# A change to a kernel

A Trainium2 kernel in raw Bass. Each change is traced through the code before it is run; then its result is given, and at the end why.

## The inputs

From the reference program:

~~~python
kernel_name = 'mk_gnn_preln_d2_gnn_r32_a3cde5'
~~~

The reference program's inputs, by name, type and shape:

~~~text
x: float32 [3125, 128]
src: int32 [100000]
dst: int32 [100000]
edge_weight: float32 [100000]
L0_gnn_ln1_g: float32 [128]
L0_gnn_ln1_b: float32 [128]
L0_gnn_W_head: float32 [128, 128]
L0_gnn_W_tail: float32 [128, 128]
L0_gnn_W_ent: float32 [128, 128]
L0_gnn_attn: float32 [1, 8, 16]
L0_gnn_ln2_g: float32 [128]
L0_gnn_ln2_b: float32 [128]
L0_gnn_W_ff1: float32 [512, 128]
L0_gnn_b_ff1: float32 [512]
L0_gnn_W_ff2: float32 [128, 512]
L0_gnn_b_ff2: float32 [128]
L1_gnn_W0: float32 [128, 128]
L1_gnn_b0: float32 [128]
L1_gnn_W1: float32 [128, 128]
L1_gnn_b1: float32 [128]
L1_gnn_W2: float32 [128, 128]
L1_gnn_b2: float32 [128]
~~~

## The kernel

This version passes the check below. Parts that the changes do not touch are left out, as marked.

~~~python
from contextlib import ExitStack
import concourse.bass as bass
from concourse import mybir
F32 = mybir.dt.float32
BF16 = mybir.dt.bfloat16
I32 = mybir.dt.int32
ALU = mybir.AluOpType
ACT = mybir.ActivationFunctionType
AX = mybir.AxisListType
P = 128
N_NODES = 3125
N_EDGES = 100000
F = 128
BN = 125
NB = N_NODES // BN
HEADS, HD = 8, 16
D_FF = 4 * F
FFC = D_FF // P
HOPS, ALPHA, SLOPE, EPS = 5, 0.15, 0.2, 1e-5
LAYERS = 3
TILES = -(-N_EDGES // P)
CHUNKS = 16
ITEM_COUNT = N_EDGES // P + NB
G = 4
SLOTS = 4
PER_ITER = G * SLOTS
ITEMS = -(-ITEM_COUNT // PER_ITER) * PER_ITER
ITERS = ITEMS // PER_ITER
GROUPS = ITERS * SLOTS
CI = ITEMS // CHUNKS
L = CI * P
GB = -(-GROUPS // P)
KB = -(-ITEMS // P)
BANK = 512
BPB = BANK // F
BANKS = -(-NB // BPB)
BIG = 1e30
EVEN = BN // 16 * 16
EVEN_TILES = TILES // 16 * 16
PAD_ITEMS = ITEMS - ITEM_COUNT
FULL_ITERS = ITERS - PAD_ITEMS
assert PAD_ITEMS < CI and CI == ITERS
AHEAD = SLOTS - 1
TABLES = HOPS - 1
WN = 5
WINDOWS = N_NODES // WN
WPB = BN // WN
WIN_ITEM_COUNT = N_EDGES // P + WINDOWS
BG = 4
BSLOTS = SLOTS // 2
BUILD_HOPS = HOPS - 1
KW = -(-WIN_ITEM_COUNT // P)
WIN_ITEMS = KW * P
BUILD_ITERS = WIN_ITEMS // (BUILD_HOPS * BSLOTS * BG)
CELL = NB * WN
assert CELL == BN
ROW = P
WIN_SPARE = BSLOTS * BG
RING = 5
assert 1 < FULL_ITERS < BUILD_ITERS < ITERS and SLOTS == 2 * BSLOTS and BG * NB * WN <= BANK
assert WINDOWS * WN == N_NODES and WPB * WN == BN and BUILD_ITERS * BUILD_HOPS * BSLOTS * BG == WIN_ITEMS
NEXT_BANK = (5, 6, 5, 6, 7)
assert NB % RING == 0 and len(NEXT_BANK) == RING
KEY = 32
assert KEY > NB
ROUND = 1.5 * 2.0 ** 23
PROJ = [(q // 2 * BANKS + q % 2 * BPB, min(NB, q // 2 * BANKS + (BPB if q % 2 == 0 else BANKS))) for q in range(7)]
assert PROJ[0][0] == 0 and PROJ[-1][1] == NB and all(p[1] == q[0] for p, q in zip(PROJ, PROJ[1:])) and 2 * BPB - 1 == BANKS
SCANS = 4
EXP_PARTS = 3
RADIX_BITS = 6
RADIX = 1 << RADIX_BITS
SORT_PASSES = 2
assert N_NODES + BN < RADIX ** SORT_PASSES
W_SUMS = (NB + 1) * F
MASKS = 10
ON_PE = 2
PE_CHUNK = CHUNKS - ON_PE
SPLIT = 3
KEY_BASE = 0x3000
REP = 4
assert PER_ITER == CHUNKS and ITEMS % CHUNKS == 0 and CHUNKS * HEADS == P and NB * BN == N_NODES
assert W_SUMS + NB + 1 <= BANKS * BANK and BANKS < 8
def bank_buckets(k):
    return k * BPB, min(NB, (k + 1) * BPB)
PARTS = ((0, (BANKS + 1) // 2), ((BANKS + 1) // 2, BANKS))
def part_buckets(part):
    return part[0] * BPB, min(NB, part[1] * BPB)
def gnn_stack(nc, a, out):
    ctx = ExitStack()
    with ctx:
        def sb(name, shape, dt=F32):
            return ctx.enter_context(nc.sbuf_tensor(name, shape, dt))
        def sem(name):
            return ctx.enter_context(nc.semaphore(name))
        def dram(name, shape, dt=F32):
            return nc.dram_tensor(name, shape, dt, kind="Internal").ap()
        tab_he = dram("tab_he", (P * NB, 2 * F))
        edge_fe = dram("edge_fe", (P, ITEMS, F))
        tab_f = dram("tab_f", (P * NB, F))
        FIELDS = ("src", "dst", "edge_weight")
# ... lines 102 to 112 left out
        ps = ctx.enter_context(nc.psum_tensor("ps", [P, 8 * BANK], F32))
        def bank(k, n=BANK):
            return ps[:, k * BANK:k * BANK + n]
# ... lines 116 to 127 left out
        iota_bn = iota_p[:, 0:BN]
# ... lines 129 to 166 left out
        picks = sb("picks", [P, ON_PE, NB, P], BF16)
        src_row = sb("src_row", [P, ON_PE, P], BF16)
        node_key = sb("node_key", [P, NB, REP], BF16)
# ... lines 170 to 172 left out
        U = sb("U", [P, 3 * L])
# ... lines 174 to 176 left out
        KEY_MAIN = L - P
# ... lines 178 to 180 left out
        def part(n):
            at[0] += n
            assert at[0] <= 3 * L
            return U[:, at[0] - n:at[0]]
# ... lines 185 to 198 left out
        hot = hot_flat.rearrange("p (s g f) -> p s g f", s=SLOTS, g=G)
# ... lines 200 to 214 left out
        def sort_part(*shape):
            n = shape[0] if len(shape) == 1 else shape[0] * shape[1]
            sort_at[0] += n
            assert sort_at[0] <= 2 * NB * F
            v = U[:, sort_at[0] - n:sort_at[0]]
            return v if len(shape) == 1 else v.rearrange("p (t c) -> p t c", c=shape[1])
# ... lines 221 to 246 left out
        def gap_part(s_, j, n):
            gap_at[0] += s_ * j * n
            return gap_f[:, gap_at[0] - s_ * j * n:gap_at[0]].rearrange("p (s j n) -> p s j n", s=s_, j=j)
# ... lines 250 to 258 left out
        def cells_of(u):
            return ring[u][0:BN].rearrange("p (w n) -> p w n", n=ROW)[:, :, 0:CELL].rearrange(
                "p w (b d) -> p w b d", b=NB)
        turned_q = hot_flat[:, 0:RING * BN].rearrange("p (u n) -> p u n", n=BN)
        def split_of(b0, b1):
            return split_low[:, b0:b1] if b1 <= 16 else split_high[:, b0 - 16:b1 - 16]
        def rest_of(k):
            b0, b1 = bank_buckets(k)
            return rest[0:BN, k % SLOTS, 0:(b1 - b0) * F].rearrange("p (b f) -> p b f", f=F)
        src_keys = sem("src_keys")
        srcs_out = sem("srcs_out")
        src_row_in = [sem(f"src_row_in{t}") for t in range(ON_PE)]
        picks_made = [sem(f"picks_made{t}") for t in range(ON_PE)]
        picks_out = [sem(f"picks_out{t}") for t in range(ON_PE)]
# ... lines 273 to 279 left out
        gaps_ready = sem("gaps_ready")
        spots_ready = sem("spots_ready")
# ... lines 282 to 356 left out
        got = [sem(f"got{k}") for k in range(SLOTS)]
        got_first = [sem(f"got_first{k}") for k in range(SLOTS)]
        got_second = [sem(f"got_second{k}") for k in range(SLOTS)]
# ... lines 360 to 365 left out
        gcn_done = sem("gcn_done")
        msgs_ready = sem("msgs_ready")
        groups_done = sem("groups_done")
        step_link = sem("step_link")
# ... lines 370 to 393 left out
        ff1_out = sem("ff1_out")
        ff2_done = sem("ff2_done")
        ff2_out = sem("ff2_out")
        x_again = sem("x_again")
        x_used = sem("x_used")
        y_out = sem("y_out")
        def staged_before(s):
            return GROUPS + AHEAD + (s - 1) * GROUPS
        def got_at(s, r, k, r0):
            each = G if s == 0 else G - 2
            before = 0 if s == 0 else G * ITERS + (G - 2) * ITERS * (s - 1)
            if k < SLOTS - 1:
                return r * (16 * each) + 16 * (before + each)
            assert s == 0
            if r0 < FULL_ITERS:
                return r * (16 * each) + 16 * each
            return r * (16 * (each - 1)) + 16 * (FULL_ITERS + each - 1)
        def led_at(s, r):
            return r * 16 + 16 * (ITERS * (s - 1) + 1)
        def picked_before(s):
            return (s - 1) * ITERS
        def cut(*at):
            return list(zip(at[:-1], at[1:]))
        def msgs_before(s):
            return GROUPS + 1 + (GROUPS + s * GROUPS if s else 0)
        def msgs_of(s):
            return 1 if s else 2
        def item_of(r, k, ahead=0):
            return r * PER_ITER + (k + ahead) * G
        def win_item(s, r, u, j=0):
            return r * (BSLOTS * BG) + ((s - 1) * BUILD_ITERS * BSLOTS * BG + u * BG + j)
        def steps_before(s):
            return (s - 1) * BUILD_ITERS * BSLOTS
        WIN_COUNT_AT, WIN_GATHER_AT, WIN_ROWS_AT, WIN_TURN_AT, WIN_OUT_AT = 8, 14, 22, 26, 31
        KEY_LOAD_AT, KEY_AT, KEY_AT2 = 33, 38, 40
        KEY_PER_ITER = CHUNKS // 4
        WHY_BOUNDED = "a count of the NB bounds at or below the item"
        WHY_WINDOWS = "a window or a spare row after them"
        def buckets_of(pe, i):
            _, b = nc.values_load_multi_w_load_instructions(bucket_row[0:1, bass.ds(i, G)], engines=(pe.engine,),
                                                            min_val=0, max_val=NB,
                                                            skip_runtime_bounds_check_because=WHY_BOUNDED)
            return b
        def proj_view(q, col):
            k, n = q % 2 * BPB, PROJ[q][1] - PROJ[q][0]
            return ps[0:BN, k * BANK:(k + n) * BANK].rearrange("p (k n) -> p k n", n=BANK)[:, :, col * F:(col + 1) * F]
        def turned_rows(v):
            return ps[:, (4, 6, 0)[v] * BANK:(4, 6, 0)[v] * BANK + KB * P]
        def nodes_of(table):
            return table.rearrange("(b p) f -> p b f", p=BN)
        def rows_of(table):
            return table.rearrange("(p b) f -> p b f", p=P)
        LOADS = 3 + 3 + LAYERS + 6 + LAYERS
        block = ctx.enter_context(nc.Block())
        @block.sync
        def _(sp):
# ... lines 450 to 490 left out
            for t in range(ON_PE):
                sp.sem_inc(picks_out[t], 16)
            sp.wait_ge(table_ready, 1)
            sp.dma_start(rows_of(tab_he[:, 0:F]), na).then_inc(table_out, 16)
            sp.dma_start(rows_of(tab_he[:, F:2 * F]), x_sb).then_inc(table_out, 16)
            def load_src_row(r, t):
                sp.dma_start(src_row[:, t, :], item_src_d[bass.ds(r, 1), t, :].rearrange(
                    "o e -> (o e)").partition_broadcast(P)).then_inc(src_row_in[t], 16)
            sp.wait_ge(srcs_out, 16 * steps)
            for t in range(ON_PE):
                load_src_row(0, t)
            for r0, r1 in cut(0, WIN_OUT_AT, FULL_ITERS, ITERS):
                if r0 == WIN_OUT_AT:
                    sp.wait_ge(win_known, 1)
                    sp.dma_start(win_d.rearrange("(k p) -> p k", p=P), win_f[:, 0, :],
                                 allow_slow_non_contiguous=True).then_inc(win_out, 16)
                    sp.wait_ge(win_cols, 4)
                    for n in range(3):
                        sp.dma_start(cols_d[:, n * WIN_ITEMS:(n + 1) * WIN_ITEMS].rearrange("p (k e) -> p k e", e=P),
                                     win_to[n]).then_inc(win_out, 16)
                with sp.Fori(r0, r1) as r:
                    for k in range(SLOTS):
                        sp.wait_ge(got[k], got_at(0, r, k, r0))
                        sp.dma_start(edge_fe[:, bass.ds(item_of(r, k), G), :],
                                     ga_wide[:, k, :, F:2 * F]).then_inc(stored[k], 16)
                        if k % 2:
                            t = k // 2
                            sp.wait_ge(picks_made[t], r + 1)
                            sp.dma_start(picks_d[bass.ds(r, 1), t].rearrange("o p n -> (o p) n"),
                                         picks[:, t].rearrange("p b e -> p (b e)")).then_inc(picks_out[t], 16)
                            load_src_row(r + 1, t)
            sp.wait_ge(shares_ready, EXP_PARTS)
            for k in range(SLOTS):
                sp.wait_ge(stored[k], 16 * (ITERS + (k == SLOTS - 1)))
            with sp.Fori(0, ITERS) as r:
                for k in range(SLOTS):
                    sp.wait_ge(groups_done, r * SLOTS + (k + 1))
# ... lines 528 to 552 left out
            def load_bucket(u, q):
                sp.dma_start(ring[u], buckets_d[:, bass.ds(q, 1), :].rearrange("p q c -> p (q c)")
                             ).then_inc(adj_in[u], 16)
# ... lines 556 to 582 left out
        def _(pool):
# ... lines 584 to 592 left out
            pool.iota(step5[:], pattern=[[WN, WPB]], base=WN - 1, channel_multiplier=-1,
                      allow_small_or_imprecise_dtypes=True).then_inc(masks_set, 1)
            pool.iota(node_key_i, pattern=[[BN, NB], [0, REP]], base=KEY_BASE, channel_multiplier=1).then_inc(masks_set, 1)
            pool.iota(win_it[:], pattern=[[P, KW]], base=0, channel_multiplier=1,
                      allow_small_or_imprecise_dtypes=True).then_inc(masks_set, 1)
# ... lines 598 to 626 left out
            def gather_pass(before, table, to, r0=0, r1=ITERS):
                with pool.Fori(r0, r1) as r:
                    for k in range(SLOTS):
                        pool.wait_ge(staged, r * SLOTS + (before + k + 1))
                        pool.sem_inc(begun, 1)
                        if table is tab_he:
                            here = G - (k == SLOTS - 1 and r0 >= FULL_ITERS)
                        else:
                            here = G - (k == SLOTS - 1) * ON_PE
                        for j in range(here):
                            landed = got if table is tab_he else (got_first, got_second, got, got)[j]
                            pool.indirect_dma_start(
                                to[:, k, j, :], None, table,
                                bass.IndirectOffsetOnAxis(ap=stage[:, k, j:j + 1], axis=0)).then_inc(landed[k], 16)
            pool.wait_ge(table_out, 2 * 16)
            gather_pass(0, tab_he, ga_wide, 0, WIN_GATHER_AT)
            pool.wait_ge(win_known, 1)
            for k in range(KW):
                pool.indirect_dma_start(win_all[:, k, :].bitcast(I32), None, tiles,
                                        bass.IndirectOffsetOnAxis(ap=win_t[:, k:k + 1], axis=0)).then_inc(win_rows_in, 16)
            for r0, r1 in cut(WIN_GATHER_AT, FULL_ITERS, ITERS):
                gather_pass(0, tab_he, ga_wide, r0, r1)
            links = [0]
            def chain(ins):
                links[0] += 1
                ins.then_inc(pool_link, 1)
                pool.wait_ge(pool_link, links[0])
            g = nc.gpsimd
# ... lines 655 to 659 left out
            chain(g.tensor_tensor(win_same[:, 1:], win_same[:, 1:],
                                  ones[:, 0:1].to_broadcast([P, WIN_ITEMS - 1]), ALU.add))
            chain(g.iota(spare0, pattern=[[1, WIN_SPARE]], base=WINDOWS, channel_multiplier=0,
                         allow_small_or_imprecise_dtypes=True))
            spares = spare0.unsqueeze(1).to_broadcast([1, WIN_ITEMS // WIN_SPARE, WIN_SPARE])
            of_steps = [x_.rearrange("o (i s) -> o i s", s=WIN_SPARE) for x_ in (wrow[0:1], wtmp, target[:])]
            chain(g.tensor_tensor(of_steps[1], of_steps[0], spares, ALU.subtract))
# ... lines 667 to 675 left out
        def _(act):
            def std(n, part=(0, BANKS)):
                c0, c1 = part_buckets(part)
                act.wait_ge(var_ready, n)
                nc.scalar.activation(stat[0:BN, 2, c0:c1], stat[0:BN, 1, c0:c1], ACT.Sqrt).then_inc(std_ready, 1)
            def turn_out(n, part):
                for k in range(*part):
                    b0, b1 = bank_buckets(k)
                    act.wait_ge(turned, n * BANKS + k + 1)
                    nc.scalar.copy(hT[:, b0 * BN:b1 * BN], bank(k, (b1 - b0) * BN)).then_inc(turned_out, 1)
            def stage_group(r, k, ahead=0):
                to = (k + ahead) % SLOTS
                nc.scalar.copy(stage[:, to, :], src_it[:, bass.ds(item_of(r, k, ahead), G)]).then_inc(staged, 1)
            def load_picks(r, t):
                act.dma_start(picks[:, t].rearrange("p b e -> p (b e)"),
                              picks_d[bass.ds(r, 1), t].rearrange("o p n -> (o p) n")).then_inc(picks_in[t], 16)
            def make_spots(s, r, k):
                for j in range(G):
                    ins = nc.scalar.activation(hot[:, k, j, :], iota_bn, ACT.Abs, scale=-1.0,
                                               bias=dloc[:, bass.ds(r * PER_ITER + (k * G + j), 1)])
                ins.then_inc(gaps_ready, 1)
                act.wait_ge(gaps_ready, r * SLOTS + ((s - 1) * GROUPS + k + 1))
                flat = hot[:, k].rearrange("p g f -> p (g f)")
                nc.scalar.activation(flat, flat, ACT.Relu, scale=-1.0, bias=ones[:, 0:1]).then_inc(spots_ready, 1)
            def copy_rows(s, r, t):
                act.wait_ge(rows_gathered, r * ON_PE + (picked_before(s) * ON_PE + t + 1))
                nc.scalar.copy(ga[:, SLOTS - 1, G - ON_PE + t], bank(7, F)).then_inc(rows_copied, 1)
            def first_groups(s):
                for k in range(SLOTS):
                    act.wait_ge(groups_done, s * GROUPS + (k + 1))
                    stage_group(0, k)
                for t in range(ON_PE):
                    load_picks(0, t)
            def stage_pass(s):
                for r0, r1 in cut(0, ITERS - 1, ITERS):
                    with act.Fori(r0, r1) as r:
                        for k in range(SLOTS):
                            if r1 < ITERS:
                                act.wait_ge(groups_done, r * SLOTS + (SLOTS + s * GROUPS + k + 1))
                                stage_group(r + 1, k)
                                if k % 2 == 0:
                                    load_picks(r + 1, k // 2)
                            if k == 1:
                                copy_rows(s, r, 1)
                            if r1 < ITERS:
                                make_spots(s, r + 1, k)
                                if k == SLOTS - 1:
                                    copy_rows(s, r + 1, 0)
            def split_table(n):
                for k in range(BANKS):
                    b0, b1 = bank_buckets(k)
                    act.wait_ge(sums_out, n * BANKS + k + 1)
                    nc.scalar.copy(split_of(b0, b1)[0:BN, :, 0, :], na[0:BN, b0:b1]).then_inc(high_ready, 1)
                make_spots(n + 1, 0, 0)
                for k in range(BANKS):
                    b0, b1 = bank_buckets(k)
                    act.wait_ge(rest_ready, n * BANKS + k + 1)
                    nc.scalar.copy(split_of(b0, b1)[0:BN, :, 1, :], rest_of(k)).then_inc(mid_ready, 1)
            for p0, p1 in ((0, EVEN), (EVEN, BN)):
                act.dma_start(h0[p0:p1], nodes_of(a["x"])[p0:p1]).then_inc(x_in, 16)
            loads = [(w_raw[:, k, :], a[n]) for k, n in enumerate(("L0_gnn_W_head", "L0_gnn_W_tail", "L0_gnn_W_ent"))]
            loads += [(ff1_raw[:], a["L0_gnn_W_ff1"].rearrange("(c p) f -> p c f", p=P)),
                      (ff2_raw[:], a["L0_gnn_W_ff2"]),
# ... lines 739 to 766 left out
                "p (k n) -> p k n", n=BANK)[:, :, 0:BN * G]).then_inc(item_degs_out, 1)
            act.wait_ge(logs_ready, 1)
            nc.scalar.activation(log_deg[0:BN], log_deg[0:BN], ACT.Ln).then_inc(logs_ready, 1)
            def score_groups(r0, r1):
                with act.Fori(r0, r1) as r:
                    for k in range(SLOTS):
                        act.wait_ge(hot_turned, r * SLOTS + (k + 1))
                        nc.scalar.copy(hot_t[:, k % 2], bank(k % 2)[0:BN].rearrange("p (g e) -> p g e", g=G)
                                       ).then_inc(hot_t_out, 1)
                        act.wait_ge(scores_done, r * SLOTS + (SLOTS + k))
                        act.wait_ge(stored[(k + AHEAD) % SLOTS], r * 16 + 16)
                        stage_group(r, k, AHEAD)
            score_groups(0, WIN_TURN_AT)
            for n in range(4):
                act.wait_ge(win_turned, n + 1)
                nc.scalar.copy(win_to[n], ps[:, 4 * BANK:4 * BANK + WIN_ITEMS].rearrange("p (k e) -> p k e", e=P)
                               ).then_inc(win_cols, 1)
            for r0, r1 in cut(WIN_TURN_AT, *range(KEY_LOAD_AT, KEY_LOAD_AT + 5), ITERS):
                if r0 == KEY_LOAD_AT:
                    act.wait_ge(key_out, 16 * (P // CHUNKS))
                    act.wait_ge(win_out, 64)
                if KEY_LOAD_AT <= r0 < KEY_LOAD_AT + 4:
# ... lines 789 to 807 left out
            for n in range(EXP_PARTS):
                nc.scalar.activation(bw[:, n * w:(n + 1) * w], bw[:, n * w:(n + 1) * w], ACT.Ln,
                                     scale=1.0 / (1.0 - ALPHA)).then_inc(sum_logs_ready, 1)
            for n in range(EXP_PARTS):
                act.wait_ge(shifted, EXP_PARTS + n + 1)
# ... lines 813 to 818 left out
            for s in range(1, HOPS):
                b0, b1 = part_buckets(PARTS[1])
                act.wait_ge(sums_out, s * BANKS)
                act.dma_start(rows_of(tab_f)[:, b0:b1], na[:, b0:b1]).then_inc(table_out, 16)
                for t in range(ON_PE):
                    act.wait_ge(picks_out[t], 16 * (ITERS + 1))
                first_groups(s)
                split_table(s - 1)
                for k in range(1, SLOTS):
                    make_spots(s, 0, k)
                copy_rows(s, 0, 0)
                stage_pass(s)
                if s == 1:
                    act.wait_ge(var_ready, 4)
                    nc.scalar.activation(dinv[0:BN], dinv[0:BN], ACT.Sqrt).then_inc(std_ready, 1)
            act.wait_ge(groups_done, SLOTS + HOPS * GROUPS)
            for p0, p1 in ((0, EVEN), (EVEN, BN)):
                act.dma_start(x_sb[p0:p1], nodes_of(a["x"])[p0:p1]).then_inc(x_again, 16)
            std(5, PARTS[0])
# ... lines 838 to 854 left out
            for n in range(LAYERS):
                with act.Fori(0, NB // RING) as r:
                    for u in range(RING):
                        act.wait_ge(conv_scaled, r * RING + (n * NB + u + 1))
                        nc.scalar.activation(turned_q[:, u, :], turned_q[:, u, :],
                                             ACT.Relu if n < LAYERS - 1 else ACT.Identity,
                                             bias=b_gcn[:, n:n + 1]).then_inc(conv_out, 1)
        @block.tensor
        def _(pe):
            def clear(banks):
                for k in banks:
                    nc.tensor.matmul(bank(k), zeros[:, 0:P], zeros[:], start=True, stop=False, skip_group_check=True)
            def sum_pass(s):
                for r0, r1 in ((0, BUILD_ITERS), (BUILD_ITERS, ITERS)) if s else ((0, ITERS),):
                    sum_groups(s, r0, r1, s > 0 and r0 == 0)
            def gather_rows(s, r, t, building):
                if building:
                    pe.wait_ge(acc_ready, r * BSLOTS + (steps_before(s) + t + 1))
                else:
                    pe.wait_ge(rows_copied, r * ON_PE + (picked_before(s) * ON_PE + t))
                pe.wait_ge(picks_in[t], r * 16 + 16 * (picked_before(s) + 1))
                for b in range(NB):
                    for n in range(SPLIT):
                        mm = nc.tensor.matmul(bank(7, F), picks[0:BN, t, b, :],
                                              split_of(b, b + 1)[0:BN, 0, n, :],
                                              start=(b == 0 and n == 0), stop=(b == NB - 1 and n == SPLIT - 1))
                mm.then_inc(rows_gathered, 1)
            def sum_groups(s, r0, r1, building):
# ... lines 883 to 886 left out
                with pe.Fori(r0, r1) as r:
                    for k in range(SLOTS):
# ... lines 889 to 892 left out
                            pe.wait_ge(prod_ready, r * BSLOTS + (steps_before(s) + u + 1))
                            pe.wait_ge(rows_copied, r * ON_PE + (picked_before(s) * ON_PE + u + 1))
                            for j in range(BG):
                                mm = nc.tensor.matmul(ps[:, 7 * BANK + j * CELL:7 * BANK + (j + 1) * CELL],
                                                      hot_p[:, u, j, :], prod[:, u, j, :], start=True, stop=True)
                            mm.then_inc(cell_sums, 1)
                        buckets = buckets_of(pe, item_of(r, k))
                        m = msgs_of(s)
                        if s:
                            pe.wait_ge(spots_ready, r * SLOTS + ((s - 1) * GROUPS + k + 1))
                        pe.wait_ge(msgs_ready, r * (m * SLOTS) + (msgs_before(s) + m * (k + 1)))
                        for j, b in enumerate(buckets):
                            if s == 1:
                                nc.tensor.matmul(ps[0:BN, bass.ds(b + W_SUMS, 1)], hot[:, k, j, :],
                                                 w_it[:, bass.ds(r * PER_ITER + (k * G + j), 1)],
                                                 start=False, stop=False, skip_group_check=True)
                            mm = nc.tensor.matmul(ps[0:BN, bass.ds(b * F, F)], hot[:, k, j, :], ga[:, k, j, :],
                                                  start=False, stop=False, skip_group_check=True)
                        mm.then_inc(groups_done, 1)
            def turn(n, rows_, part):
                pe.wait_ge(h_ready, len(PARTS) * n + PARTS.index(part) + 1)
                for k in range(*part):
                    b0, b1 = bank_buckets(k)
                    for b in range(b0, b1):
                        t = nc.tensor.transpose(bank(k)[:, (b - b0) * BN:(b - b0 + 1) * BN], rows_[0:BN, b, :],
                                                ident[0:BN, 0:BN])
                    t.then_inc(turned, 1)
# ... lines 920 to 971 left out
            for kb in range(GB):
                with pe.Fori(0, min(per_block, ITERS - kb * per_block)) as r:
                    for k in range(SLOTS):
                        pe.wait_ge(hots_ready, r * SLOTS + (kb * per_block * SLOTS + k + 1))
# ... lines 976 to 980 left out
            for k in range(GB * G):
                mm = nc.tensor.matmul(small[0:BN, 0:NB], item_deg[:, k // G, :, k % G], grp_hot[:, k, :],
                                      start=(k == 0), stop=(k == GB * G - 1))
            mm.then_inc(degs_ready, 1)
            pe.wait_ge(scaled, 1)
            pe.wait_ge(bucket_in, 16)
            def score_groups(r0, r1):
                with pe.Fori(r0, r1) as r:
                    for k in range(SLOTS):
                        pe.wait_ge(msgs_ready, r * SLOTS + (k + 1))
                        for j in range(G):
                            t = nc.tensor.transpose(bank(k % 2)[0:BN, j * P:(j + 1) * P], hot[:, k, j, :], ident[:])
                        t.then_inc(hot_turned, 1)
                        buckets = buckets_of(pe, item_of(r, k))
                        pe.wait_ge(hot_t_out, r * SLOTS + (k + 1))
                        pe.wait_ge(scores_done, r * SLOTS + (SLOTS + k - 1))
                        for j, b in enumerate(buckets):
                            mm = nc.tensor.matmul(bank(2 + k % 2)[:, j * F:(j + 1) * F], hot_t[:, k % 2, j, :],
                                                  nb_pad[0:BN, bass.ds(b, 1), :].rearrange("p b f -> p (b f)"),
                                                  start=True, stop=True)
                        mm.then_inc(tails_ready, 1)
            score_groups(0, WIN_COUNT_AT)
            pe.wait_ge(win_counted, 1)
            half = -(-NB // 2)
            nc.tensor.matmul(bank(4, half * WPB), ones[0:BN, :], win_tmp[0][0:BN, 0:half * WPB], start=True, stop=True)
            nc.tensor.matmul(bank(5, (NB - half) * WPB), ones[0:BN, :], win_tmp[0][0:BN, half * WPB:],
                             start=True, stop=True).then_inc(win_summed, 1)
            score_groups(WIN_COUNT_AT, WIN_TURN_AT)
            for n in range(4):
# ... lines 1010 to 1015 left out
                t.then_inc(win_turned, 1)
            score_groups(WIN_TURN_AT, ITERS)
            pe.wait_ge(scores_done, SLOTS + GROUPS)
            by_chunk = ex_it[:].rearrange("p (j c) h -> p j (c h)", c=CHUNKS)
            for n in range(-(-CI // BPB)):
# ... lines 1021 to 1082 left out
            def next_product(n, r, u):
                pe.wait_ge(conv_out, r * RING + (n * NB + u + 1))
                if n or u >= 2:
                    pe.wait_ge(next_out, r * RING + (n * NB + u - 1))
                nc.tensor.matmul(bank(NEXT_BANK[u], F)[0:BN], turned_q[:, u, :],
                                 w_gcn[:, n + 1, :] if n < LAYERS - 1 else ident[:],
                                 start=True, stop=True).then_inc(next_done, 1)
# ... lines 1090 to 1105 left out
        def _(dve):
            count = [0]
            def link(ins):
                count[0] += 1
                ins.then_inc(dve_link, 1)
                dve.wait_ge(dve_link, count[0])
            v = nc.vector
            def tt(to, x, y, op):
                link(v.tensor_tensor(to, x, y, op))
# ... lines 1115 to 1127 left out
            def over_f(x):
                return x.unsqueeze(2).to_broadcast([BN, x.shape[1], F])
            def over_nodes(k, n=NB):
                return rowvec[0:BN, k:k + 1, :].to_broadcast([BN, n, F])
            def onehots(to, r, k, ahead=0):
                return v.tensor_tensor(to[:, (k + ahead) % SLOTS],
                                       dloc[:, bass.ds(item_of(r, k, ahead), G)].unsqueeze(2).to_broadcast([P, G, BN]),
                                       iota_bn.unsqueeze(1).to_broadcast([P, G, BN]), ALU.is_equal)
            def message_pass(s):
                if s == 0:
                    first_hop()
                else:
                    for r0, r1 in cut(0, BUILD_ITERS, ITERS):
                        message_groups(s, r0, r1)
                dve.wait_ge(groups_done, SLOTS + (s + 1) * GROUPS)
            def build_factors(s, r, u):
                for j in range(BG):
                    i = win_item(s, r, u, j)
                    v.tensor_scalar(hot_p[:, u, j, :], iota_p[:], win_p[:, bass.ds(i, 1)], None, ALU.is_equal)
                    ins = v.tensor_scalar(prod[:, u, j, :], iota_bn, win_b[:, bass.ds(i, 1)], win_w[:, bass.ds(i, 1)],
                                          ALU.is_equal, ALU.mult)
                ins.then_inc(prod_ready, 1)
            def build_sums(s, r, u):
                dve.wait_ge(cell_sums, r * BSLOTS + (steps_before(s) + u + 1))
                dve.wait_ge(acc_out[u], r * (16 * BG) + 16 * BG * ((s - 1) * BUILD_ITERS + 1))
                for j in range(BG):
                    before = win_acc[:, u, j - 1, 0:CELL] if j else win_acc[:, (u - 1) % BSLOTS, BG - 1, 0:CELL]
                    ins = v.scalar_tensor_tensor(
                        out=win_acc[:, u, j, 0:CELL], in0=before,
                        scalar=win_same[:, bass.ds(win_item(s, r, u, j), 1)],
                        in1=ps[:, 7 * BANK + j * CELL:7 * BANK + (j + 1) * CELL], op0=ALU.mult, op1=ALU.add)
                    if j < BG - 1:
                        ins.then_inc(sum_link, 1)
                        dve.wait_ge(sum_link, r * (BSLOTS * (BG - 1)) + ((steps_before(s) + u) * (BG - 1) + j + 1))
                ins.then_inc(acc_ready, 1)
                dve.wait_ge(acc_ready, r * BSLOTS + (steps_before(s) + u + 2))
            def weigh(r, k):
                rows_ = ga[:, k].rearrange("p g (h d) -> p (g h) d", h=HEADS)
                by = ex_it[:, bass.ds(item_of(r, k), G), :].rearrange("p g h -> p (g h)").unsqueeze(2).to_broadcast(
                    [P, G * HEADS, HD])
                v.tensor_tensor(rows_, rows_, by, ALU.mult).then_inc(msgs_ready, 1)
            def first_hop():
                with dve.Fori(0, ITERS) as r:
                    for k in range(SLOTS):
                        dve.wait_ge(loaded[k], r * 16 + 16)
                        onehots(hot, r, k).then_inc(msgs_ready, 1)
                        weigh(r, k)
            def message_groups(s, r0, r1):
                with dve.Fori(r0, r1) as r:
                    for k in range(SLOTS):
                        dve.wait_ge(got_first[k], led_at(s, r))
                        dve.wait_ge(got_second[k], led_at(s, r))
                        if k < SLOTS - 1:
                            dve.wait_ge(got[k], got_at(s, r, k, r0))
                        else:
                            dve.wait_ge(rows_copied, r * ON_PE + (picked_before(s) * ON_PE + ON_PE))
                        weigh(r, k)
                        if r0 < BUILD_ITERS:
                            if k % 2:
                                build_sums(s, r, k // 2)
                            if k < BSLOTS:
                                build_factors(s, r, k)
            def split_table(n):
                def rests(k):
                    b0, b1 = bank_buckets(k)
                    dve.wait_ge(high_ready, n * BANKS + k + 1)
                    if k >= SLOTS:
                        dve.wait_ge(split_ready, n * BANKS + k - SLOTS + 1)
                    v.tensor_tensor(rest_of(k), na[0:BN, b0:b1], split_of(b0, b1)[0:BN, :, 0, :],
                                    ALU.subtract).then_inc(rest_ready, 1)
                def lows(k):
                    b0, b1 = bank_buckets(k)
                    dve.wait_ge(mid_ready, n * BANKS + k + 1)
                    v.tensor_tensor(split_of(b0, b1)[0:BN, :, 2, :], rest_of(k), split_of(b0, b1)[0:BN, :, 1, :],
                                    ALU.subtract).then_inc(split_ready, 1)
                for k in range(BANKS + 2):
                    if k < BANKS:
                        rests(k)
                    if k >= 2:
                        lows(k - 2)
            def sort_edges():
                sort_count = [0]
                def chain(ins):
                    sort_count[0] += 1
                    ins.then_inc(sort_link, 1)
                    dve.wait_ge(sort_link, sort_count[0])
                dve.wait_ge(sort_in, 32)
# ... lines 1215 to 1219 left out
                for n in range(SORT_PASSES):
# ... lines 1221 to 1233 left out
                    STEPS = 8 + 4 * (n == 0)
                    with dve.Fori(0, TILES) as r:
                        def step(ins):
                            steps[0] += 1
                            ins.then_inc(sort_link, 1)
                            dve.wait_ge(sort_link, r * STEPS + (before + steps[0]))
                        v.tensor_tensor(s_hot, s_iota, s_digit[:, bass.ds(r, 1)].to_broadcast([P, RADIX]),
                                        ALU.is_equal).then_inc(sort_hot, 1)
                        step(v.tensor_copy(s_move, edges[:, bass.ds(r, 1), :].rearrange("p t c -> p (t c)")))
                        dve.wait_ge(sort_prefix, r + (n * TILES + 1))
# ... lines 1244 to 1362 left out
            dve.sem_inc(table_ready, 1)
            link(v.tensor_copy(iota_g, iota_bn.unsqueeze(2).to_broadcast([P, BN, G])))
            link(v.tensor_copy(dloc_b, dloc[:]))
            with dve.Fori(0, ITERS) as r:
                for k in range(SLOTS):
                    dve.wait_ge(hots_used, r * SLOTS + (k + 1))
                    v.tensor_tensor(hot_b[:, k], dloc_b[:, bass.ds(item_of(r, k), G)].unsqueeze(1).to_broadcast([P, BN, G]),
                                    iota_g, ALU.is_equal).then_inc(hots_ready, 1)
            dve.wait_ge(degs_ready, 1)
            v.tensor_scalar(log_deg[0:BN], small[0:BN, 0:NB], 1.0, None, ALU.max).then_inc(logs_ready, 1)
            link(v.tensor_copy(deg_n[0:BN], small[0:BN, 0:NB]))
            dve.wait_ge(logs_ready, 2)
            link(v.tensor_scalar(log_deg[0:BN], log_deg[0:BN], 1.0 / HD, None, ALU.mult))
            v.tensor_tensor(nb_[0:BN, 0:NB], nb_[0:BN, 0:NB], over_f(log_deg[0:BN]), ALU.mult).then_inc(scaled, 1)
            attn_ps = bank(7, F)
            link(v.tensor_copy(attn_ps, rowvec[:, ATTN, :]))
            onehots(hot, 0, 0).then_inc(msgs_ready, 1)
            def reduce_scores(r, k):
                dve.wait_ge(step_link, r * (3 * SLOTS) + (3 * k + 3))
                v.tensor_reduce(ex_it[:, bass.ds(item_of(r, k), G), :],
                                ga_wide[:, k % SLOTS, :, 0:F].rearrange("p g (h d) -> p g h d", h=HEADS),
                                AX.X, ALU.add).then_inc(scores_done, 1)
            def make_picks(r, t):
                dve.wait_ge(src_row_in[t], r * 16 + 16)
                dve.wait_ge(picks_out[t], r * 16 + 16)
                by = [P, NB, P // REP, REP]
                v.tensor_tensor(picks[:, t].rearrange("p b (m q) -> p b m q", q=REP),
                                src_row[:, t].rearrange("p (m q) -> p m q", q=REP).unsqueeze(1).to_broadcast(by),
                                node_key[:].unsqueeze(2).to_broadcast(by), ALU.is_equal).then_inc(picks_made[t], 1)
            def score_groups(r0, r1):
                with dve.Fori(r0, r1) as r:
                    for k in range(SLOTS):
                        onehots(hot, r, k, 1).then_inc(msgs_ready, 1)
                        if k % 2 == 0:
                            make_picks(r, k // 2)
                        heads = ga_wide[:, k, :, 0:F]
                        dve.wait_ge(got[k], got_at(0, r, k, r0))
                        dve.wait_ge(tails_ready, r * SLOTS + (k + 1))
                        v.tensor_tensor(heads, heads, bank(2 + k % 2).rearrange("p (g f) -> p g f", g=G),
                                        ALU.mult).then_inc(step_link, 1)
                        if k or r0:
                            reduce_scores(r, k - 1)
                        dve.wait_ge(step_link, r * (3 * SLOTS) + (3 * k + 1))
                        v.scalar_tensor_tensor(out=heads, in0=heads, scalar=SLOPE, in1=heads, op0=ALU.mult,
                                               op1=ALU.max).then_inc(step_link, 1)
                        dve.wait_ge(step_link, r * (3 * SLOTS) + (3 * k + 2))
                        v.tensor_tensor(heads, heads, attn_ps.unsqueeze(1).to_broadcast([P, G, F]),
                                        ALU.mult).then_inc(step_link, 1)
            dve.wait_ge(srcs_out, 16 * (P // CHUNKS))
# ... lines 1412 to 1418 left out
            tt(before_deg, run_deg, deg_n[0:BN], ALU.subtract)
            tt(by_window[0:BN], deg_n[0:BN].unsqueeze(2).to_broadcast([BN, NB, WPB]),
               step5[0:BN].unsqueeze(1).to_broadcast([BN, NB, WPB]), ALU.mult)
            v.tensor_tensor(by_window[0:BN], by_window[0:BN], before_deg.unsqueeze(2).to_broadcast([BN, NB, WPB]),
                            ALU.add).then_inc(win_counted, 1)
            dve.wait_ge(win_summed, 1)
            half = -(-NB // 2) * WPB
            link(v.tensor_copy(ends_i.bitcast(I32)[:, 0:half], bank(4, half)))
            link(v.tensor_copy(ends_i.bitcast(I32)[:, half:], bank(5, WINDOWS - half)))
            link(v.tensor_scalar(ends_i.bitcast(I32), ends_i.bitcast(I32), P.bit_length() - 1, None,
                                 ALU.arith_shift_right))
            link(v.tensor_copy(ends_at, ends_i.bitcast(I32)))
            link(v.tensor_scalar(stat[:, 2, :], iota_bn[:, 0:NB], float(WPB), 1.0, ALU.mult, ALU.add))
            tt(by_window, by_window, stat[:, 2, :].unsqueeze(2).to_broadcast([P, NB, WPB]), ALU.add)
            tt(by_window, by_window, iota_bn[:, 0:WPB].unsqueeze(1).to_broadcast([P, NB, WPB]), ALU.add)
            for k in range(KW):
# ... lines 1435 to 1466 left out
            reduce_scores(ITERS - 1, SLOTS - 1)
            dve.wait_ge(scores_done, SLOTS + GROUPS)
            for k in range(SLOTS):
                dve.wait_ge(stored[k], 16 * (ITERS + (k == SLOTS - 1)))
            dve.sem_inc(key_free, 1)
            dve.wait_ge(score_out, -(-CI // BPB))
# ... lines 1473 to 1581 left out
            def add_loops(n, r, u):
                dve.wait_ge(adj_in[u % RING], r * 16 + 16 * (n * (NB // RING) + u // RING + 1))
                own = cells_of(u % RING)[:, :, bass.ds(r * RING + u, 1), :].rearrange("p w b d -> p w (b d)")
                v.tensor_tensor(own, own, ident[0:BN, 0:BN].rearrange("p (w d) -> p w d", d=WN),
                                ALU.add).then_inc(loops_in, 1)
            def scale_bucket(n, r, u):
                dve.wait_ge(conv_done, r * RING + (n * NB + u + 1))
                v.tensor_tensor(turned_q[:, u, :], bank(u, BN), dinv_row[:, bass.ds(r * (RING * BN) + u * BN, BN)],
                                ALU.mult).then_inc(conv_scaled, 1)
            def next_rows(n, r, u):
                dve.wait_ge(next_done, r * RING + (n * NB + u + 1))
                to = (na, nb_)[n % 2][0:BN, bass.ds(r * RING + u, 1), :].rearrange("p b f -> p (b f)")
                if n < LAYERS - 1:
                    ins = v.tensor_scalar(to, bank(NEXT_BANK[u], F)[0:BN], dinv[0:BN, bass.ds(r * RING + u, 1)], None,
                                          ALU.mult)
                else:
                    ins = v.tensor_tensor(to, bank(NEXT_BANK[u], F)[0:BN],
                                          h0[0:BN, bass.ds(r * RING + u, 1), :].rearrange("p b f -> p (b f)"), ALU.add)
                ins.then_inc(next_out, 1)
            for n in range(LAYERS):
                add_loops(n, 0, 0)
# ... lines 1603 to 1611 left out
_EDGE = {"src": 0, "dst": N_NODES + BN, "edge_weight": 0}
def kernel(**inputs):
# ... lines 1614 to 1618 left out
    for name, value in inputs.items():
# ... lines 1620 to 1623 left out
        args[name] = nc.dram_tensor("in_" + name, x.shape, mybir.dt.from_np(x.dtype), kind="ExternalInput").ap()
    out = nc.dram_tensor("out_0", (N_NODES, F), F32, kind="ExternalOutput").ap()
# ... lines 1626 to 1629 left out
~~~

## The check

Each version is built for the chip and then run in the instruction-level simulator with its race detector on. The run must end, and the outputs must be finite and agree with the reference within bounds. A version can fail by a data race, a semaphore race, a deadlock, NaN or inf, wrong values, a read of memory that it has not written, or a refusal by the build. The simulator fills memory that was never written with NaN and refuses most reads of bytes that still belong to an earlier tile.

## Change 1, to the kernel above

~~~diff
--- before.py
+++ after.py
@@ -400,14 +400,16 @@
         def staged_before(s):
             return GROUPS + AHEAD + (s - 1) * GROUPS
         def got_at(s, r, k, r0):
-            each = G if s == 0 else G - 2
-            before = 0 if s == 0 else G * ITERS + (G - 2) * ITERS * (s - 1)
+            each = G - 1 if s == 0 else G - 2
+            before = 0 if s == 0 else (G - 1) * ITERS + (G - 2) * ITERS * (s - 1)
             if k < SLOTS - 1:
                 return r * (16 * each) + 16 * (before + each)
             assert s == 0
             if r0 < FULL_ITERS:
                 return r * (16 * each) + 16 * each
             return r * (16 * (each - 1)) + 16 * (FULL_ITERS + each - 1)
+        def first_at(s, r):
+            return r * 16 + 16 * (ITERS * s + 1)
         def led_at(s, r):
             return r * 16 + 16 * (ITERS * (s - 1) + 1)
         def picked_before(s):
@@ -415,7 +417,9 @@
         def cut(*at):
             return list(zip(at[:-1], at[1:]))
         def msgs_before(s):
-            return GROUPS + 1 + (GROUPS + s * GROUPS if s else 0)
+            return GROUPS + s * GROUPS if s else 0
+        def spots_before(s):
+            return GROUPS + 1 + (s - 1) * GROUPS
         def msgs_of(s):
             return 1 if s else 2
         def item_of(r, k, ahead=0):
@@ -510,6 +514,7 @@
                                      win_to[n]).then_inc(win_out, 16)
                 with sp.Fori(r0, r1) as r:
                     for k in range(SLOTS):
+                        sp.wait_ge(got_first[k], first_at(0, r))
                         sp.wait_ge(got[k], got_at(0, r, k, r0))
                         sp.dma_start(edge_fe[:, bass.ds(item_of(r, k), G), :],
                                      ga_wide[:, k, :, F:2 * F]).then_inc(stored[k], 16)
@@ -634,7 +639,8 @@
                         else:
                             here = G - (k == SLOTS - 1) * ON_PE
                         for j in range(here):
-                            landed = got if table is tab_he else (got_first, got_second, got, got)[j]
+                            landed = ((got, got, got_first, got) if table is tab_he else
+                                      (got_first, got_second, got, got))[j]
                             pool.indirect_dma_start(
                                 to[:, k, j, :], None, table,
                                 bass.IndirectOffsetOnAxis(ap=stage[:, k, j:j + 1], axis=0)).then_inc(landed[k], 16)
@@ -689,13 +695,13 @@
             def load_picks(r, t):
                 act.dma_start(picks[:, t].rearrange("p b e -> p (b e)"),
                               picks_d[bass.ds(r, 1), t].rearrange("o p n -> (o p) n")).then_inc(picks_in[t], 16)
-            def make_spots(s, r, k):
+            def make_spots(before, r, k):
                 for j in range(G):
-                    ins = nc.scalar.activation(hot[:, k, j, :], iota_bn, ACT.Abs, scale=-1.0,
+                    ins = nc.scalar.activation(hot[:, k % SLOTS, j, :], iota_bn, ACT.Abs, scale=-1.0,
                                                bias=dloc[:, bass.ds(r * PER_ITER + (k * G + j), 1)])
                 ins.then_inc(gaps_ready, 1)
-                act.wait_ge(gaps_ready, r * SLOTS + ((s - 1) * GROUPS + k + 1))
-                flat = hot[:, k].rearrange("p g f -> p (g f)")
+                act.wait_ge(gaps_ready, r * SLOTS + (before + k + 1))
+                flat = hot[:, k % SLOTS].rearrange("p g f -> p (g f)")
                 nc.scalar.activation(flat, flat, ACT.Relu, scale=-1.0, bias=ones[:, 0:1]).then_inc(spots_ready, 1)
             def copy_rows(s, r, t):
                 act.wait_ge(rows_gathered, r * ON_PE + (picked_before(s) * ON_PE + t + 1))
@@ -718,7 +724,7 @@
                             if k == 1:
                                 copy_rows(s, r, 1)
                             if r1 < ITERS:
-                                make_spots(s, r + 1, k)
+                                make_spots(spots_before(s), r + 1, k)
                                 if k == SLOTS - 1:
                                     copy_rows(s, r + 1, 0)
             def split_table(n):
@@ -726,7 +732,7 @@
                     b0, b1 = bank_buckets(k)
                     act.wait_ge(sums_out, n * BANKS + k + 1)
                     nc.scalar.copy(split_of(b0, b1)[0:BN, :, 0, :], na[0:BN, b0:b1]).then_inc(high_ready, 1)
-                make_spots(n + 1, 0, 0)
+                make_spots(spots_before(n + 1), 0, 0)
                 for k in range(BANKS):
                     b0, b1 = bank_buckets(k)
                     act.wait_ge(rest_ready, n * BANKS + k + 1)
@@ -773,9 +779,11 @@
                         act.wait_ge(hot_turned, r * SLOTS + (k + 1))
                         nc.scalar.copy(hot_t[:, k % 2], bank(k % 2)[0:BN].rearrange("p (g e) -> p g e", g=G)
                                        ).then_inc(hot_t_out, 1)
+                        make_spots(0, r, k + 1)
                         act.wait_ge(scores_done, r * SLOTS + (SLOTS + k))
                         act.wait_ge(stored[(k + AHEAD) % SLOTS], r * 16 + 16)
                         stage_group(r, k, AHEAD)
+            make_spots(0, 0, 0)
             score_groups(0, WIN_TURN_AT)
             for n in range(4):
                 act.wait_ge(win_turned, n + 1)
@@ -825,7 +833,7 @@
                 first_groups(s)
                 split_table(s - 1)
                 for k in range(1, SLOTS):
-                    make_spots(s, 0, k)
+                    make_spots(spots_before(s), 0, k)
                 copy_rows(s, 0, 0)
                 stage_pass(s)
                 if s == 1:
@@ -899,7 +907,7 @@
                         buckets = buckets_of(pe, item_of(r, k))
                         m = msgs_of(s)
                         if s:
-                            pe.wait_ge(spots_ready, r * SLOTS + ((s - 1) * GROUPS + k + 1))
+                            pe.wait_ge(spots_ready, r * SLOTS + (spots_before(s) + k + 1))
                         pe.wait_ge(msgs_ready, r * (m * SLOTS) + (msgs_before(s) + m * (k + 1)))
                         for j, b in enumerate(buckets):
                             if s == 1:
@@ -987,7 +995,7 @@
             def score_groups(r0, r1):
                 with pe.Fori(r0, r1) as r:
                     for k in range(SLOTS):
-                        pe.wait_ge(msgs_ready, r * SLOTS + (k + 1))
+                        pe.wait_ge(spots_ready, r * SLOTS + (k + 1))
                         for j in range(G):
                             t = nc.tensor.transpose(bank(k % 2)[0:BN, j * P:(j + 1) * P], hot[:, k, j, :], ident[:])
                         t.then_inc(hot_turned, 1)
@@ -1175,7 +1183,7 @@
             def message_groups(s, r0, r1):
                 with dve.Fori(r0, r1) as r:
                     for k in range(SLOTS):
-                        dve.wait_ge(got_first[k], led_at(s, r))
+                        dve.wait_ge(got_first[k], first_at(s, r))
                         dve.wait_ge(got_second[k], led_at(s, r))
                         if k < SLOTS - 1:
                             dve.wait_ge(got[k], got_at(s, r, k, r0))
@@ -1376,25 +1384,27 @@
             v.tensor_tensor(nb_[0:BN, 0:NB], nb_[0:BN, 0:NB], over_f(log_deg[0:BN]), ALU.mult).then_inc(scaled, 1)
             attn_ps = bank(7, F)
             link(v.tensor_copy(attn_ps, rowvec[:, ATTN, :]))
-            onehots(hot, 0, 0).then_inc(msgs_ready, 1)
             def reduce_scores(r, k):
                 dve.wait_ge(step_link, r * (3 * SLOTS) + (3 * k + 3))
                 v.tensor_reduce(ex_it[:, bass.ds(item_of(r, k), G), :],
                                 ga_wide[:, k % SLOTS, :, 0:F].rearrange("p g (h d) -> p g h d", h=HEADS),
                                 AX.X, ALU.add).then_inc(scores_done, 1)
-            def make_picks(r, t):
-                dve.wait_ge(src_row_in[t], r * 16 + 16)
-                dve.wait_ge(picks_out[t], r * 16 + 16)
-                by = [P, NB, P // REP, REP]
-                v.tensor_tensor(picks[:, t].rearrange("p b (m q) -> p b m q", q=REP),
-                                src_row[:, t].rearrange("p (m q) -> p m q", q=REP).unsqueeze(1).to_broadcast(by),
-                                node_key[:].unsqueeze(2).to_broadcast(by), ALU.is_equal).then_inc(picks_made[t], 1)
+            def make_picks(r, t, half):
+                if half == 0:
+                    dve.wait_ge(src_row_in[t], r * 16 + 16)
+                    dve.wait_ge(picks_out[t], r * 16 + 16)
+                b0, b1 = ((0, NB // 2), (NB // 2, NB))[half]
+                by = [P, b1 - b0, P // REP, REP]
+                ins = v.tensor_tensor(picks[:, t, b0:b1].rearrange("p b (m q) -> p b m q", q=REP),
+                                      src_row[:, t].rearrange("p (m q) -> p m q", q=REP).unsqueeze(1).to_broadcast(by),
+                                      node_key[:, b0:b1].unsqueeze(2).to_broadcast(by), ALU.is_equal)
+                if half:
+                    ins.then_inc(picks_made[t], 1)
             def score_groups(r0, r1):
                 with dve.Fori(r0, r1) as r:
                     for k in range(SLOTS):
-                        onehots(hot, r, k, 1).then_inc(msgs_ready, 1)
-                        if k % 2 == 0:
-                            make_picks(r, k // 2)
+                        dve.wait_ge(got_first[k], first_at(0, r))
+                        make_picks(r, k // 2, k % 2)
                         heads = ga_wide[:, k, :, 0:F]
                         dve.wait_ge(got[k], got_at(0, r, k, r0))
                         dve.wait_ge(tails_ready, r * SLOTS + (k + 1))
~~~

### Trace

1. The hunks, in order.
 - `got_at`: three gathers per group instead of four for s = 0, with `before` rescaled. `first_at` is new, for `got_first`.
 - `msgs_before` loses `GROUPS + 1`; `spots_before` is new.
 - SP: an added `got_first[k]` wait before the `edge_fe` store.
 - Pool: j = 2 of the `tab_he` pass goes to `got_first`.
 - `make_spots` takes a base count and uses `k % SLOTS`; three callers are adapted.
 - ACT `score_groups`: `make_spots(0, r, k + 1)`, with `make_spots(0, 0, 0)` before the loops. It writes `hot` and increments `gaps_ready` and `spots_ready`.
 - PE: the first hops' `spots_ready` base; scoring waits `spots_ready` instead of `msgs_ready`.
 - DVE: `first_at` in `message_groups`; `onehots` leaves scoring; `make_picks` is split into halves; a `got_first` wait in scoring.

2. Constants. ITEM_COUNT = 781 + 25 = 806, ITERS = 51, ITEMS = 816, GROUPS = 204, PAD_ITEMS = 10, FULL_ITERS = 41.

3. `got` in pass 0. For k < 3, j = 0, 1, 3 give 48 per trip, and `got_at` is 48r + 48: 48 at r = 0, 1248 at r = 25, 2448 at r = 50. For k = 3 and r < 41 it is the same. From r = 41, `here` is 3, so j = 0, 1 give 32. After trip 41 the true total is 41·48 + 32 = 2000, and the formula gives 32·41 + 16·(41 + 2) = 2000. At r = 50 it gives 1600 + 688 = 2288, against 1968 + 10·32 = 2288. Exact.

4. `got_first`. j = 2 is issued even when `here` is 3, so every slot receives 16 per trip. `first_at(0, r)` = 16r + 16, ending at 816. For s = 1 the earlier total is 51·16, and `first_at(1, 0)` = 16·52 = 832. For s = 4, r = 50: 16·(50 + 205) = 4080 = 16·5·51. `got_second` takes nothing in pass 0, so `led_at` stays right there. For s ≥ 1, k < 3, `got` starts from 3·51·16 and `before` is (G − 1)·ITERS; two increments per trip follow. Exact.

5. Can a later gather's increment meet a wait meant for an earlier one? The gather of slot k in the next trip needs `staged`, and ACT stages only after `scores_done` of the slot's previous group and `stored` of that slot. `scores_done` follows DVE's waits on both semaphores; `stored` follows SP's two waits. At ACT group g the wait `scores_done` ≥ SLOTS + g (its initial SLOTS implied by the reset base) means groups to g − 1 are reduced, and group g + 3 uses slot (g − 1) % 4. So both consumers have passed before new increments begin. The Trainium skill warns that partial DMA counts prove nothing; here each wait asks for the full sum of everything outstanding.

6. Data covered. SP stores all four j of `ga_wide[:, k, :, F:2*F]` and DVE multiplies all four in `heads`. With j = 2 moved away, each needs both waits; SP has both, and DVE waits `got_first` before `make_picks` and `got` before the multiply. In `message_groups` all of `got_first`, `got_second` and `got` or `rows_copied` remain.

7. `msgs_ready`. Scoring formerly gave 1 + 204 = 205; both sources are removed. The first hop gives two per group (`onehots`, `weigh`), and PE waits 8r + 2(k + 1) from base 0: 2 at the start, 408 at the end. For s = 1 the base is 204 + 204 = 408, then +204 per hop. Exact among the printed lines; the lines left out of `sum_groups` and `kernel` are not judged.

8. `spots_ready` and `gaps_ready`. Scoring: the initial call makes 1, waiting `gaps_ready` ≥ 1 with before = 0, k = 0. In the loop, `make_spots(0, r, k + 1)` waits 4r + k + 2. At (0, 0) that is 2; at (50, 3) it is 205. The total is 205 = GROUPS + 1, and `spots_before(1)` = 205. For s = 1, `make_spots(205, 0, 0)` waits 206, the next value. The stage loop makes r + 1 up to 50, so 204 per hop; `spots_before(2)` = 409. Exact on both semaphores and on PE's wait. The ACT loops after `KEY_LOAD_AT` are partly left out; the cut covers the trips to ITERS.

9. Is `hot` overwritten too early in scoring? ACT at group g waits `hot_turned` ≥ g + 1, then writes slot (g + 1) % 4, last read by transposes of group g − 3. Those precede on PE and are counted already. PE's group g + 1 waits `spots_ready` ≥ g + 2, incremented by the Relu after the Abs writes were awaited through `gaps_ready`. Producer, in-place rewrite and reader are all ordered.

10. Is the first write, `make_spots(0, 0, 0)`, too early compared with DVE's old `onehots(hot, 0, 0)`? ACT has waited `logs_ready` ≥ 1, which DVE posts after `degs_ready`, so PE is done with the degree matmuls and with `hot_b`. Between that point and the old write DVE touched `log_deg`, `deg_n`, `nb_` and `attn_ps`, and its only outside wait was `logs_ready` ≥ 2 from ACT itself. `deg_n` and `nb_` must survive scoring. `dloc` was written before DVE's `dloc_b` copy, hence before that post. No new overlap appears.

11. Bounds and values. The last call reads `dloc` columns 800 + 16 .. 819; the old `onehots(hot, 50, 3, 1)` read `ds(816, 4)`, the same columns. Their declaration is left out, but PE transposes only groups 0..203, so slot 0's extra result is consumed by nobody. For integers |dloc − iota| followed by relu(1 − d) is exactly the one-hot. The Trainium skill puts relu and abs in every activation table set, so the added calls stay legal beside the other functions.

12. Does that last extra write collide with the first hop's `onehots(hot, 0, 0)`? DVE can leave scoring while ACT still runs it, because `tails_ready` needs only `hot_t_out`. Then DVE waits `score_out`, and later phases use ACT's `Ln` results behind `sum_logs_ready`; those ACT instructions follow `make_spots` in its queue, which the Trainium skill calls strict FIFO. The shares precede the first hop, so the write is ordered.

13. PE without `msgs_ready` as back-pressure. Transposes for group g write bank g % 2, previously copied by ACT for g − 2; PE waited `hot_t_out` ≥ g before the matmuls of g − 1, covering g − 2. Banks 2 and 3 remain guarded by `scores_done` ≥ SLOTS + g − 1, meaning groups through g − 2 were reduced. Bank 7 holds `attn_ps`; scoring's printed matmuls do not touch it. `scaled` still orders `nb_`.

14. `make_picks`. k = 0, 1 do t = 0 with b 0..12 and 12..25; k = 2, 3 do t = 1. The shapes are [P, 12, 32, 4] and [P, 13, 32, 4], and `node_key[:, b0:b1]` matches. Only half 1 increments `picks_made`, once per trip, which SP awaits as r + 1 at k = 1 and 3. Is half 0 finished by then? Between the halves DVE waits `step_link` on later instructions of its own group, and DVE runs in order. Half 0 waits `src_row_in` and `picks_out`; half 1 uses the same data, since SP reloads `src_row` only after `picks_made`.

15. Deadlock? DVE at g waits the gather of g, which needs groups to g − 4 reduced; already done. SP at (r, 1) needs half 1 from DVE (r, 1), which needs gather (r, 1), staged long before. DVE (r, 0) needs SP (r − 1, 1); DVE (r, 2) needs SP (r − 1, 3), which needs DVE (r − 1, 3). ACT's new calls wait only on its own `gaps_ready`. There is no cycle.

16. Weighing. The counts match at first, middle and last trips, and the moved producer is ordered. The riskiest new access is ACT's write of `hot[:, (k + 1) % SLOTS]`, closed by `act.wait_ge(hot_turned, r * SLOTS + (k + 1))`. Remaining doubt lies in left-out aliases and `dloc` columns past 816. The forecast is a pass.

Verdict before the run: it passes the check (chance of passing: 84 in 100).

### Result

The version passed the check. It also gave the right result on a Trainium2 chip.

## Why change 1 passed

A near version failed with a semaphore race:

~~~text
SemaphoreRace: DVE (I-10136) waits for semaphore $204 got0 >= 48, which can be met by Pool (I-1088) (incremented it to 16), Pool (I-1091) (incremented it to 32), Pool (I-1094) (incremented it to 48) and also by Pool (I-1091) (incremented it to 32), Pool (I-1094) (incremented it to 48), Pool (I-1097) (incremented it to 64): on hardware the wait may pass after either.
~~~

From that version to this one:

~~~diff
--- before.py
+++ after.py
@@ -401,6 +401,6 @@
             return GROUPS + AHEAD + (s - 1) * GROUPS
         def got_at(s, r, k, r0):
-            each = G if s == 0 else G - 2
-            before = 0 if s == 0 else G * ITERS + (G - 2) * ITERS * (s - 1)
+            each = G - 1 if s == 0 else G - 2
+            before = 0 if s == 0 else (G - 1) * ITERS + (G - 2) * ITERS * (s - 1)
             if k < SLOTS - 1:
                 return r * (16 * each) + 16 * (before + each)
@@ -409,4 +409,6 @@
                 return r * (16 * each) + 16 * each
             return r * (16 * (each - 1)) + 16 * (FULL_ITERS + each - 1)
+        def first_at(s, r):
+            return r * 16 + 16 * (ITERS * s + 1)
         def led_at(s, r):
             return r * 16 + 16 * (ITERS * (s - 1) + 1)
@@ -513,4 +515,5 @@
                 with sp.Fori(r0, r1) as r:
                     for k in range(SLOTS):
+                        sp.wait_ge(got_first[k], first_at(0, r))
                         sp.wait_ge(got[k], got_at(0, r, k, r0))
                         sp.dma_start(edge_fe[:, bass.ds(item_of(r, k), G), :],
@@ -637,5 +640,6 @@
                             here = G - (k == SLOTS - 1) * ON_PE
                         for j in range(here):
-                            landed = got if table is tab_he else (got_first, got_second, got, got)[j]
+                            landed = ((got, got, got_first, got) if table is tab_he else
+                                      (got_first, got_second, got, got))[j]
                             pool.indirect_dma_start(
                                 to[:, k, j, :], None, table,
@@ -1180,5 +1184,5 @@
                 with dve.Fori(r0, r1) as r:
                     for k in range(SLOTS):
-                        dve.wait_ge(got_first[k], led_at(s, r))
+                        dve.wait_ge(got_first[k], first_at(s, r))
                         dve.wait_ge(got_second[k], led_at(s, r))
                         if k < SLOTS - 1:
@@ -1400,5 +1404,5 @@
                 with dve.Fori(r0, r1) as r:
                     for k in range(SLOTS):
-                        dve.wait_ge(got[k], got_at(0, r, k, r0) - 16)
+                        dve.wait_ge(got_first[k], first_at(0, r))
                         make_picks(r, k // 2, k % 2)
                         heads = ga_wide[:, k, :, 0:F]
~~~

The easiest place to break is DVE's early wait in `score_groups`, placed before `make_picks`. Four gathers per full group serve slot k, and DVE waits for part of them before `make_picks`.

The near version asked `dve.wait_ge(got[k], got_at(0, r, k, r0) - 16)` while all four gathers incremented `got`. At the first trip that is 64 - 16 = 48. The message shows two sets that meet it: I-1088, I-1091, I-1094, or I-1091, I-1094, I-1097. Any three of four will do, so the wait names no definite gathers. That rule comes from the message. The DMA page of the Trainium skill agrees for transfers sharing a semaphore: an early count may be filled by another one's increments.

The passing version sends j = 2 to `got_first` by `((got, got, got_first, got) if table is tab_he else`. `first_at(0, r)` = 16r + 16 can then be met only by that gather. `got` keeps three per full group, and `got_at` asks for all of them (48 at r = 0). Store and multiply need all four rows, so SP gains `sp.wait_ge(got_first[k], first_at(0, r))`, and DVE passes both waits before `heads` is multiplied.

In the near version DVE also waited for the full `got_at` before the multiply; wrong data from its early wait is unlikely on a chip (not run).

The trace in hindsight. The forecast was right. Steps 3 to 6 decided it: `got` recounts to 48 at r = 0 and 2288 for slot 3 at r = 50, `got_first` to 816 after pass 0 and 4080 after the last, and every reader of the four rows needs both semaphores. Step 5 asked the very question the near version fails and closed it by full sums. Step 1's label "the first hops'" is loose, since PE uses `spots_before(s)` under `if s:`, in the hops after the first, as step 8 counts it. Step 5 took the initial `SLOTS` of `scores_done` as implied; steps 10 to 12 rested on left-out lines for `dloc`, `hot_b` and the shares before the first hop. The pass, and the right result on the chip, settle the doubts about aliases and `dloc` columns past 816 for these inputs.

To carry over. When a wait is moved earlier to catch part of a group of DMAs, check that every increment on that semaphore which it does not count is ordered after the wait or after the increments that it counts. If not, one cure is to give the early DMA its own semaphore, and every reader of the whole group must then be ordered after the DMAs on both.
